# A change to a kernel

A Trainium2 kernel in raw Bass. Each change is traced through the code before it is run; then its result is given, and at the end why.

## The inputs

From the reference program:

~~~python
kernel_name = 'mk_adj_seq_d2_adj_256_106f50'
~~~

The reference program's inputs, by name, type and shape:

~~~text
x: float32 [64, 256, 256]
adj: int32 [64, 256, 256]
L0_gnn_Wq: float32 [256, 256]
L0_gnn_bq: float32 [256]
L0_gnn_Wk: float32 [256, 256]
L0_gnn_bk: float32 [256]
L0_gnn_Wv: float32 [4, 256, 256]
L0_gnn_bv: float32 [4, 256]
L0_gnn_Wo: float32 [256, 256]
L0_gnn_bo: float32 [256]
L0_gnn_W1: float32 [256, 1024]
L0_gnn_b1: float32 [1024]
L0_gnn_W2: float32 [1024, 256]
L0_gnn_b2: float32 [256]
L0_gnn_g1: float32 [256]
L0_gnn_beta1: float32 [256]
L0_gnn_g2: float32 [256]
L0_gnn_beta2: float32 [256]
L1_gnn_Wq: float32 [256, 256]
L1_gnn_Wk: float32 [256, 256]
L1_gnn_Wv: float32 [256, 256]
L1_gnn_Wffn: float32 [256, 512]
L1_gnn_g1: float32 [256]
L1_gnn_b1: float32 [256]
L1_gnn_g2: float32 [256]
L1_gnn_b2: float32 [256]
~~~

## The kernel

This version passes the check below. Parts that the changes do not touch are left out, as marked.

~~~python
import concourse.bass as bass
from concourse import mybir
from contextlib import ExitStack
G, N, D = 64, 256, 256
H = 8
DH = D // H
FF = 1024
P = 128
NT = N // P
KT = D // P
FT = FF // P
GH = P // DH
NG = H // GH
PAIRS = H // 2
CH = 2
NCH = FT // CH
STK = 3 * DH
TALL = STK + 2
SHIFT = P
# ... lines 20 to 25 stand in the diff
STAGED = 4
FIRST = 2
# ... lines 28 to 33 left out
AX = mybir.AxisListType
class Signal:
    def __init__(self, sem, per):
        self.sem, self.per = sem, per
    def at(self, graph, n=None):
        return graph * self.per + (self.per if n is None else n)
# ... lines 40 to 44 left out
def ran(graph, back):
    if Path.general:
        return False
    return not isinstance(graph, int) or 0 <= graph - back < G
def slot(h):
    return h % GH * NG + h // GH
# ... lines 51 to 61 left out
def build(nc, x, xT, adj, adjT, w):
    ctx = ExitStack()
    with ctx:
        out = w["out"]
        def sb(name, shape, dt=F32):
            return ctx.enter_context(nc.sbuf_tensor(name, shape, dt))
        def hilo(name, shape):
            return sb(name + "_hi", shape, F32R), sb(name + "_lo", shape, F32R)
        def sem(name):
            return ctx.enter_context(nc.semaphore(name))
# ... lines 72 to 81 left out
        fold_c = sb("fold_c", [P, 3, KT])
        bv0_c, b2_c, b2_n = fold_c[:, 0], fold_c[:, 1], fold_c[:, 2]
# ... lines 84 to 90 stand in the diff
        power = sb("power", [P, NT])
        eps = sb("eps", [P, NT])
        known = sb("known", [P, 1])
        lowest = sb("lowest", [P, 1])
        bad = sb("bad", [P, 1])
        flag = sb("flag", [1, 1], I32)
        carrier = sb("carrier", [P, 2])
        xt = sb("xt", [P, KT, N])
        xn = sb("xn", [P, NT, D])
        adj_a = sb("adj_a", [P, NT, N], I32)
        rel1 = sb("rel1", [P, NT, N], BF16)
        off_q = sb("off_q", [P, NT, N], BF16)
# ... lines 103 to 106 left out
        stack_r = sb("stack_r", [STK, 2, H, N], F32R)
# ... lines 108 to 110 left out
        leaky_s = sb("leaky_s", [P, SLOTS, 2, NT, N])
        adj_q = sb("adj_q", [P, NT, N], I32)
        low_r = sb("low_r", [P, PAIRS, 2, NT])
# ... lines 114 to 118 left out
        masked_p = probs1, leaky_s[:, 1:3].rearrange("p s k t n -> p (s k) t n")
# ... lines 120 to 124 left out
        act = sb("act", [P, SLOTS, CH, N])
        act_hi, act_lo = hilo("act_r", [P, SLOTS, CH, N])
# ... lines 127 to 135 left out
        rstd = sb("rstd", [P, 4, 2, NT])
        pair = [ctx.enter_context(nc.psum_tensor(f"pair{s}", [P, 2, NT, N], F32)) for s in range(4)]
# ... lines 138 to 144 stand in the diff
        ld_xt, ld_xn, ld_adj_a = sig("ld_xt", 16), sig("ld_xn", 16), sig("ld_adj_a", 16)
        ld_adj_r = sig("ld_adj_r", 16)
        xt_hi_done, xt_split = sig("xt_hi_done"), sig("xt_split")
        rel1_done, off_done = sig("rel1_done"), sig("off_done")
        q_mm, v_mm = sig("q_mm", 2), sig("v_mm", 2)
        qk_hi_done, qk_split, v_done = sig("qk_hi_done", 2), sig("qk_split", 2), sig("v_done", 2)
        stacked_a = [sig(f"stacked_a{h}", 16 * 3) for h in range(GH)]
        sa_mm, mx_a_done, amt_mm = sig("sa_mm", PAIRS), sig("mx_a_done", PAIRS), sig("amt_mm")
        ashift_hi, ashift, ashifted = sig("ashift_hi"), sig("ashift"), sig("ashifted", 32)
        sta_mm, probs_a, probs1_done = sig("sta_mm", PAIRS), sig("probs_a", PAIRS), sig("probs1_done", PAIRS)
# ... lines 155 to 158 left out
        LN_A, LN_M, LN_H, LN_O = range(4)
        ln_stats = [sig(n + "_stats", 2) for n in ln]
        ln_mv = [sig(n + "_mv", 2) for n in ln]
        ln_var = [sig(n + "_var") for n in ln]
        ln_rstd = [sig(n + "_rstd") for n in ln]
        ln_mid = [sig(n + "_mid", 2) for n in ln]
        ln_done = [sig(n + "_done", 2) for n in ln]
        x1t_mm, x1t_hi_done, x1t_split = sig("x1t_mm"), sig("x1t_hi_done"), sig("x1t_split")
        up_mm, act_done, act_hi_done, act_split = (sig("up_mm", NCH), sig("act_done", NCH),
                                                   sig("act_hi_done", NCH), sig("act_split", NCH))
        down_mm, down_part, res_m_done = sig("down_mm"), sig("down_part", NCH - 1), sig("res_m_done")
# ... lines 170 to 172 left out
        stacked_r = [sig(f"stacked_r{h}", 16 * 3) for h in range(GH)]
        sr_mm, low_done, leaky_done, low_r_done = (sig("sr_mm", PAIRS), sig("low_done", PAIRS), sig("leaky_done", PAIRS),
# ... lines 175 to 178 left out
        ffn_mm, ffn_part, x2k_done, stored = sig("ffn_mm"), sig("ffn_part"), sig("x2k_done"), sig("stored", 16)
# ... lines 180 to 187 left out
        ready = sem("ready")
# ... lines 189 to 217 left out
        def _(sp):
# ... lines 219 to 238 left out
            def body(g0, g1, g2, g3):
# ... lines 240 to 243 left out
                if g2 is not None:
                    sp.wait_ge(ashift.sem, ashift.at(g2))
                    for s in range(2):
                        sp.dma_start(stack_a[STK + s:STK + s + 1, 0, :, :].bitcast(F32),
                                     shift_a[32 * s:32 * s + H, :].bitcast(F32)).then_inc(ashifted.sem, 16)
# ... lines 249 to 265 left out
                if g0 is not None:
                    sp.wait_ge(ln_done[LN_O].sem, ln_done[LN_O].at(g0))
                    sp.dma_start(out[g0 - path.general * G].rearrange("(t p) c -> p t c", p=P), result[:]).then_inc(stored.sem, 16)
# ... lines 269 to 294 left out
            sp.wait_ge(stored.sem, stored.at(G - 1))
            sp.wait_ge(flag_ready, 1)
            found = sp.value_load(flag[0:1, 0:1], min_val=0, max_val=P)
            with sp.If(found > 0):
                path.general = True
                with sp.Fori(0, G) as i:
                    graph = i + G
                    sp.wait_ge(stored.sem, stored.before(graph))
# ... lines 303 to 306 left out
                sp.wait_ge(stored.sem, stored.at(2 * G - 1))
                path.general = False
        @block.gpsimd
        def _(pool):
            nc.gpsimd.memset(ident[:], 0.0).then_inc(pool_ready, 1)
# ... lines 312 to 314 left out
            nc.gpsimd.memset(carrier[:], 0.0).then_inc(pool_ready, 1)
# ... lines 316 to 321 left out
            def make_rstd(k, graph):
                nc.gpsimd.tensor_tensor(rstd[:, k, 0, :], mv[:, k, :, 1], eps[:], ALU.add).then_inc(ln_var[k].sem, 1)
# ... lines 324 to 332 left out
            def residual():
                for t in range(NT):
                    last = nc.gpsimd.tensor_tensor(x2k[:, t], x2[:, t], norm[:, LB2], ALU.add)
# ... lines 336 to 347 left out
            def body(g0, g1, g2, g3):
                if g1 is not None:
                    pool.wait_ge(att_hi_done.sem, att_hi_done.at(g1))
                    low(att_lo[:], att[:], att_hi[:]).then_inc(att_split.sem, 1)
                    pool.wait_ge(ln_mv[LN_A].sem, ln_mv[LN_A].at(g1))
                    make_rstd(LN_A, g1)
                    pool.wait_ge(act_hi_done.sem, act_hi_done.at(g1, 1))
                    low(act_lo[:, 0], act[:, 0], act_hi[:, 0]).then_inc(act_split.sem, 1)
                    pool.wait_ge(act_hi_done.sem, act_hi_done.at(g1, 2))
                    low(act_lo[:, 1], act[:, 1], act_hi[:, 1]).then_inc(act_split.sem, 1)
                    pool.wait_ge(act_hi_done.sem, act_hi_done.at(g1, 3))
                    low(act_lo[:, 2], act[:, 2], act_hi[:, 2]).then_inc(act_split.sem, 1)
                    pool.wait_ge(act_hi_done.sem, act_hi_done.at(g1))
                    low(act_lo[:, 0], act[:, 0], act_hi[:, 0]).then_inc(act_split.sem, 1)
                if g3 is not None:
# ... lines 363 to 371 stand in the diff
                    make_rstd(LN_M, g1)
                if g2 is not None:
                    pool.wait_ge(probs_a.sem, probs_a.at(g2, 1))
                    pool.wait_ge(rel1_done.sem, rel1_done.at(g2))
                    masked(0).then_inc(probs1_done.sem, 1)
# ... lines 377 to 383 stand in the diff
                    pool.wait_ge(probs_a.sem, probs_a.at(g2, 3))
                    masked(2).then_inc(probs1_done.sem, 1)
                    pool.wait_ge(probs_a.sem, probs_a.at(g2))
# ... lines 387 to 389 left out
                if g0 is not None:
                    pool.wait_ge(ln_mv[LN_O].sem, ln_mv[LN_O].at(g0))
                    make_rstd(LN_O, g0)
# ... lines 393 to 395 left out
            with pool.If(found > 0):
                path.general = True
                with pool.Fori(0, G) as i:
                    graph = i + G
                    pool.wait_ge(stored.sem, stored.before(graph))
# ... lines 401 to 406 left out
        def _(act_e):
# ... lines 408 to 417 left out
            nc.scalar.activation(b2_n, b2_c, ACT.Copy, scale=-1.0).then_inc(f_neg, 1)
# ... lines 419 to 423 left out
            def low(p, b):
                return nc.scalar.activation(leaky_s[:, p % SLOTS], pair[b][:], ACT.Copy, scale=ALPHA)
            def exp_rows(p):
# ... lines 427 to 433 stand in the diff
                for m in range(NG):
                    last = nc.scalar.activation(qk_hi[:, t, m], bank(b)[:, m], ACT.Identity, bias=col[:, m:m + 1])
                return last
            def gelu(c, b):
                for f in range(CH):
                    t = CH * c + f
                    last = nc.scalar.activation(act[:, c % SLOTS, f], bank(b)[:, f], ACT.Gelu, bias=b1_c[:, t:t + 1])
                return last
            def exp_cols(p, b):
                g, q = p // 2, p % 2
                return nc.scalar.activation(probs[:, g, 2 * q:2 * q + 2], pair[b][:], ACT.Exp, scale=SCALE)
            def body(g0, g1, g2, g3):
                if g0 is not None:
                    act_e.wait_ge(sr_mm.sem, sr_mm.at(g0))
                    low(3, B_RR[3]).then_inc(low_done.sem, 1)
                if g1 is not None:
                    act_e.wait_ge(up_mm.sem, up_mm.at(g1, 1))
                    gelu(0, B_UP[0]).then_inc(act_done.sem, 1)
                    act_e.wait_ge(up_mm.sem, up_mm.at(g1, 2))
                    gelu(1, B_UP[1]).then_inc(act_done.sem, 1)
                    act_e.wait_ge(up_mm.sem, up_mm.at(g1, 3))
                    gelu(2, B_UP[2]).then_inc(act_done.sem, 1)
                if g0 is not None:
                    act_e.wait_ge(turned_mm.sem, turned_mm.at(g0, 2))
                    copy(probs[:, :, 1], pair[B_TN[1]][:]).then_inc(probs_r.sem, 1)
                if g1 is not None:
                    act_e.wait_ge(act_split.sem, act_split.at(g1, 1))
# ... lines 461 to 467 stand in the diff
                    act_e.wait_ge(turned_mm.sem, turned_mm.at(g0, 3))
                    copy(probs[:, :, 2], pair[B_TN[2]][:]).then_inc(probs_r.sem, 1)
                    act_e.wait_ge(turned_mm.sem, turned_mm.at(g0))
                    copy(probs[:, :, 3], pair[B_TN[3]][:]).then_inc(probs_r.sem, 1)
                    act_e.wait_ge(pvr_mm.sem, pvr_mm.at(g0))
                    copy(att[:], bank(B_RV)).then_inc(att_r_done.sem, 1)
                if g2 is not None:
                    act_e.wait_ge(sta_mm.sem, sta_mm.at(g2, 1))
                    exp_cols(0, B_AC[0]).then_inc(probs_a.sem, 1)
                    act_e.wait_ge(sta_mm.sem, sta_mm.at(g2, 2))
                    exp_cols(1, B_AC[1]).then_inc(probs_a.sem, 1)
                if g1 is not None:
                    act_e.wait_ge(x2t_mm.sem, x2t_mm.at(g1))
                    copy(x2t_hi[:], bank(B_X2T)).then_inc(x2t_hi_done.sem, 1)
                if g2 is not None:
                    act_e.wait_ge(sta_mm.sem, sta_mm.at(g2, 3))
                    exp_cols(2, B_AC[2]).then_inc(probs_a.sem, 1)
                    act_e.wait_ge(sta_mm.sem, sta_mm.at(g2))
                    exp_cols(3, B_AC[3]).then_inc(probs_a.sem, 1)
                if g1 is not None:
                    act_e.wait_ge(rq_mm.sem, rq_mm.at(g1, 1))
                    copy(qk_hi[:, 0], bank(B_LQ)).then_inc(rqk_hi_done.sem, 1)
                    act_e.wait_ge(rq_mm.sem, rq_mm.at(g1))
                    copy(qk_hi[:, 1], bank(B_LK)).then_inc(rqk_hi_done.sem, 1)
                if g0 is not None:
                    act_e.wait_ge(n1t_mm.sem, n1t_mm.at(g0))
                    copy(n1t_hi[:], bank(B_N1T)).then_inc(n1t_hi_done.sem, 1)
                if g1 is not None:
                    act_e.wait_ge(rv_mm.sem, rv_mm.at(g1))
                    copy(v_r[:], bank(B_LV)).then_inc(rv_done.sem, 1)
                    act_e.wait_ge(sr_mm.sem, sr_mm.at(g1, 1))
                    low(0, B_RR[0]).then_inc(low_done.sem, 1)
# ... lines 500 to 510 stand in the diff
                    exp_rows(0).then_inc(exp_r_done.sem, 1)
                    act_e.wait_ge(low_r_done.sem, low_r_done.at(g1, 2))
# ... lines 513 to 516 left out
                if g1 is not None:
                    act_e.wait_ge(turned_mm.sem, turned_mm.at(g1, 1))
                    copy(probs[:, :, 0], pair[B_TN[0]][:]).then_inc(probs_r.sem, 1)
                    low(2, B_RR[2]).then_inc(low_done.sem, 1)
                if g3 is not None:
                    act_e.wait_ge(q_mm.sem, q_mm.at(g3))
# ... lines 523 to 532 left out
            with act_e.If(found > 0):
                path.general = True
                with act_e.Fori(0, G) as i:
                    graph = i + G
                    act_e.wait_ge(stored.sem, stored.before(graph))
# ... lines 538 to 540 left out
                    body(graph, None, None, None)
                path.general = False
# ... lines 543 to 549 stand in the diff
                nc.vector.tensor_copy(selr[32 * r:32 * r + 32, :], ident[0:32, c0:c0 + H]).then_inc(ready, 1)
            nc.vector.tensor_copy(stack_a[STK:TALL, 1].rearrange("p h n -> p (h n)"),
                                  ones[STK:TALL, 0:1].broadcast_to([TALL - STK, H * N])).then_inc(ready, 1)
# ... lines 553 to 557 left out
            def other_weights():
                dve.wait_ge(late_loaded, 16 * N_LATE)
                dve.wait_ge(f_done, 2)
                nc.vector.tensor_tensor(norm[:, E1], norm[:, E1], b2_row, ALU.add).then_inc(bias_done, 1)
                nc.vector.tensor_tensor(bias_f[:, 2 * D:], bias_f[:, 2 * D:], wo_row, ALU.add).then_inc(bias_done, 1)
# ... lines 563 to 565 left out
                nc.vector.tensor_tensor(bias_r[32:33, D:], bias_f[:, 2 * D:], bias_r[0:1, D:], ALU.subtract).then_inc(bias_done, 1)
                weights(FIRST_W, STAGES + FIRST_W)
# ... lines 568 to 578 stand in the diff
                                        W["wv"][0][:, :, r * D:(r + 1) * D], ALU.subtract).then_inc(ready, 1)
            def last_weights():
# ... lines 581 to 593 left out
            def statistics(k, src, graph):
# ... lines 595 to 597 left out
                nc.vector.tensor_copy(carrier[:, 0:1], carrier[:, 1:2])
                for t in range(NT):
                    nc.vector.bn_aggr(mv[:, k, t], stats[:, k, t]).then_inc(ln_mv[k].sem, 1)
            def centre(k, src, gain, dst):
                for t in range(NT):
                    nc.vector.scalar_tensor_tensor(dst[:, t], src[:, t], mv[:, k, t, 0:1], norm[:, gain], ALU.subtract,
                                                          ALU.mult).then_inc(ln_mid[k].sem, 1)
            def rescale(k, dst, offset):
                for t in range(NT):
                    nc.vector.scalar_tensor_tensor(dst[:, t], dst[:, t], rstd[:, k, 1, t:t + 1], offset(t),
                                                   ALU.mult, ALU.add).then_inc(ln_done[k].sem, 1)
            def further_terms(attn):
                i = attn - G
                dve.wait_ge(probs1_done.sem, probs1_done.at(attn))
                for k in range(TERMS):
# ... lines 613 to 628 left out
                    else:
# ... lines 630 to 638 left out
                        nc.vector.scalar_tensor_tensor(rel1[:], adj_a[:], 3, rel1[:], ALU.is_gt, ALU.add
                                                       ).then_inc(x_masked.sem, 1)
                dve.wait_ge(x_pv.sem, x_pv.at(i))
# ... lines 642 to 650 stand in the diff
            def biased_low(t, b, col):
                for m in range(NG):
                    last = nc.vector.scalar_tensor_tensor(qk_lo[:, t, m], bank(b)[:, m], col[:, m:m + 1],
                                                          qk_hi[:, t, m], ALU.add, ALU.subtract)
# ... lines 655 to 660 left out
            def body(g0, g1, g2, g3):
# ... lines 662 to 667 left out
                if g1 is not None:
                    dve.wait_ge(down_mm.sem, down_mm.at(g1))
                    nc.vector.tensor_tensor(res[:], bank(B_DN), x1[:], ALU.add).then_inc(res_m_done.sem, 1)
                    dve.wait_ge(res_m_done.sem, res_m_done.at(g1))
                    statistics(LN_M, res, g1)
                if g2 is not None:
# ... lines 674 to 691 stand in the diff
                if g1 is not None:
                    dve.wait_ge(x2t_hi_done.sem, x2t_hi_done.at(g1))
                    lo_part(x2t_lo, B_X2T, x2t_hi).then_inc(x2t_split.sem, 1)
                    dve.wait_ge(ld_adj_r.sem, ld_adj_r.at(g1))
                    nc.vector.tensor_scalar(off_q[:], adj_q[:], 0, NEG, ALU.is_le, ALU.mult).then_inc(off_done.sem, 1)
                if g0 is not None:
                    dve.wait_ge(ln_mv[LN_H].sem, ln_mv[LN_H].at(g0))
                    centre(LN_H, n1, LG1, n1)
                if g2 is not None and not path.general:
                    dve.wait_ge(rel1_done.sem, rel1_done.at(g2))
                    nc.vector.scalar_tensor_tensor(adj_a[:], adj_a[:], 0, rel1[:], ALU.is_equal, ALU.add,
                                                   accum_out=known[:]).then_inc(known_done.sem, 1)
                if g0 is not None:
                    dve.wait_ge(ln_mid[LN_H].sem, ln_mid[LN_H].at(g0))
                    dve.wait_ge(ln_rstd[LN_H].sem, ln_rstd[LN_H].at(g0))
                    rescale(LN_H, n1, row(LB1))
                if g1 is not None:
                    dve.wait_ge(rqk_hi_done.sem, rqk_hi_done.at(g1, 1))
                    nc.vector.tensor_tensor(qk_lo[:, 0], bank(B_LQ), qk_hi[:, 0], ALU.subtract).then_inc(rqk_split.sem, 1)
                    dve.wait_ge(rqk_hi_done.sem, rqk_hi_done.at(g1))
                    nc.vector.tensor_tensor(qk_lo[:, 1], bank(B_LK), qk_hi[:, 1], ALU.subtract).then_inc(rqk_split.sem, 1)
                if g0 is not None:
                    dve.wait_ge(n1t_hi_done.sem, n1t_hi_done.at(g0))
                    lo_part(n1t_lo, B_N1T, n1t_hi).then_inc(n1t_split.sem, 1)
# ... lines 716 to 720 left out
                if g0 is not None:
                    dve.wait_ge(ffn_mm.sem, ffn_mm.at(g0))
                    statistics(LN_O, bank(B_FFN), g0)
                    dve.wait_ge(ln_mv[LN_O].sem, ln_mv[LN_O].at(g0))
                    centre(LN_O, bank(B_FFN), LG2, result)
                if g1 is not None:
                    dve.wait_ge(low_done.sem, low_done.at(g1, 1))
                    leaky(0, B_RR[0]).then_inc(leaky_done.sem, 1)
                if g2 is not None:
                    dve.wait_ge(pv1_mm.sem, pv1_mm.at(g2))
                    dve.wait_ge(rden_a.sem, rden_a.at(g2))
                    nc.vector.tensor_tensor(att[:], bank(B_AO), att[:], ALU.mult).then_inc(att_a.sem, 1)
                    dve.wait_ge(att_a.sem, att_a.at(g2))
# ... lines 734 to 744 stand in the diff
                    nc.vector.tensor_tensor(res[:], bank(B_WO), xn[:], ALU.add).then_inc(res_a_done.sem, 1)
                    dve.wait_ge(res_a_done.sem, res_a_done.at(g2))
# ... lines 747 to 750 left out
                if g2 is not None:
                    dve.wait_ge(ln_mv[LN_A].sem, ln_mv[LN_A].at(g2))
                    centre(LN_A, res, G1, x1)
                    dve.wait_ge(ln_mid[LN_A].sem, ln_mid[LN_A].at(g2))
                    dve.wait_ge(ln_rstd[LN_A].sem, ln_rstd[LN_A].at(g2))
                    rescale(LN_A, x1, row(E1))
                if g1 is not None:
                    dve.wait_ge(low_done.sem, low_done.at(g1, 3))
                    leaky(2, B_RR[2]).then_inc(leaky_done.sem, 1)
# ... lines 760 to 764 left out
                    biased_low(1, B_K, bk_c).then_inc(qk_split.sem, 1)
                if g1 is not None:
# ... lines 767 to 773 stand in the diff
                    rescale(LN_O, result, lambda t: x2k[:, t])
                if g2 is not None:
                    dve.wait_ge(act_done.sem, act_done.at(g2, 1))
# ... lines 777 to 783 stand in the diff
                    dve.wait_ge(act_done.sem, act_done.at(g2, 3))
                    nc.vector.tensor_copy(act_hi[:, 2], act[:, 2]).then_inc(act_hi_done.sem, 1)
                if g3 is not None:
# ... lines 787 to 793 left out
                        weights(STAGES + FIRST_W, n_pieces - 4)
# ... lines 795 to 802 stand in the diff
                if g3 is not None:
# ... lines 804 to 808 left out
                    shift(bank(B_AMT)[0:H, 0, :], shift_a, g3, ashift_hi, ashift)
# ... lines 810 to 817 left out
            with dve.If(found > 0):
                path.general = True
                with dve.Fori(0, G) as i:
                    graph = i + G
                    dve.wait_ge(stored.sem, stored.before(graph))
# ... lines 823 to 828 left out
        def _(pe):
            mm = nc.tensor.matmul
            def products(dst, lhs, rhs, depth, start=True, stop=True, skip=False):
                steps = [(i, j, t) for i, j in ((0, 0), (0, 1), (1, 0)) for t in range(depth)]
                for n, (i, j, t) in enumerate(steps):
                    last = mm(dst, lhs(i, t), rhs(j, t), start=start and n == 0, stop=stop and n == len(steps) - 1,
                              skip_group_check=skip)
                return last
            def add_bias(dst, row, skip=False):
                return mm(dst, onesr[:], row, start=False, stop=True, skip_group_check=skip)
            def cols(pair, m):
                return lambda i, t: pair[i][:, t, m * P:(m + 1) * P]
            def whole(pair):
                return lambda j, t: pair[j][:, t, :]
            def transposed(b, src):
                for k in range(KT):
                    for t in range(NT):
                        last = nc.tensor.transpose(bank(b)[:, k, t * P:(t + 1) * P], src[:, t, k * P:(k + 1) * P], ident[:])
# ... lines 847 to 851 left out
            def values(b, g, v, pr, first, stop):
                for t in range(NT):
                    for h in range(GH):
                        last = mm(bank(b)[h * DH:(h + 1) * DH, g, :], v(t, g * GH + h), pr(h, t),
                                  start=first and t == 0, stop=stop and t == NT - 1, skip_group_check=True)
                return last
            def plain(g):
# ... lines 859 to 870 stand in the diff
                    for t in range(NT):
                        for c in range(NT):
                            last = nc.tensor.transpose(pair[b][:, k, c, t * P:(t + 1) * P],
                                                       leaky_s[:, p % SLOTS, k, t, c * P:(c + 1) * P], ident[:])
# ... lines 875 to 900 left out
            def down(c):
# ... lines 902 to 907 left out
                last.then_inc(down_mm.sem if c == NCH - 1 else down_part.sem, 1)
# ... lines 909 to 921 left out
            def maxima_turned(b):
                for t in range(NT):
                    last = nc.tensor.transpose(bank(b)[0:H, 0, t * P:(t + 1) * P], mx_a[:, t, :], ident[:])
                return last
            def half_ffn(xts, k0, first):
                for t in range(NT):
                    last = products(bank(B_FFN)[:, t], lambda i, k: xts[i][:, k, t * P:(t + 1) * P],
# ... lines 929 to 934 left out
            def further_values(graph):
# ... lines 936 to 938 left out
                for k in range(TERMS):
                    if k < 2:
                        pe.wait_ge(x_ready.sem, x_ready.at(i, 2 * k + 2))
                        for t in range(NT):
                            products(bank(B_X)[:, t], lambda a, c: parts[a][:, c, t * P:(t + 1) * P],
                                     lambda a, c: wx[a][:, 0, c, :], KT, stop=False)
                            last = mm(bank(B_X)[:, t], selr[:, 0:1].broadcast_to([SHIFT, P]), x_shift[:],
# ... lines 946 to 948 left out
                    for g in range(NG):
# ... lines 950 to 956 stand in the diff
            pe.wait_ge(f_neg, 1)
            wo_f, w1_f = staged(FOLD_W[0], pieces[FOLD_W[0]][0]), [staged(i, pieces[i][0]) for i in FOLD_W[1:]]
            mm(bank(B_X)[:, 0, 0:FT], ident[:], b1_c, start=True, stop=False, skip_group_check=True)
            for m in range(FT):
                for k in range(KT):
                    mm(bank(B_X)[:, 0, m:m + 1], w1_f[k][:, 0, m * P:(m + 1) * P], b2_n[:, k:k + 1],
                       start=False, stop=k == KT - 1, skip_group_check=True)
            for k in range(KT):
                last = mm(bank(B_X)[0:1, 1], bv0_c[:, k:k + 1], wo_f[:, k], start=k == 0, stop=k == KT - 1, skip_group_check=True)
            last.then_inc(f_mm, 1)
            pe.wait_ge(f_done, 2)
            pe.wait_ge(w_split, FIRST_W)
# ... lines 969 to 993 stand in the diff
                        pe.wait_ge(res_a_done.sem, res_a_done.at(g1 + 1))
                    pe.wait_ge(exp_r_done.sem, exp_r_done.at(g1, 1))
                    turn(0, B_TN[0]).then_inc(turned_mm.sem, 1)
                if g3 is not None:
                    projection("wk", (xt_hi, xt_lo), B_K).then_inc(q_mm.sem, 1)
                    pe.wait_ge(qk_split.sem, qk_split.at(g3, 1))
                    vee(1, B_V[1]).then_inc(v_mm.sem, 1)
                if g2 is not None:
# ... lines 1002 to 1011 stand in the diff
                    up(0, B_UP[0]).then_inc(up_mm.sem, 1)
                    if ran(g2, -1):
# ... lines 1014 to 1047 stand in the diff
                    down(2)
                if g1 is not None:
                    if ran(g1, -2):
# ... lines 1051 to 1053 left out
                if g3 is not None:
                    pe.wait_ge(mx_a_done.sem, mx_a_done.at(g3))
                    maxima_turned(B_AMT).then_inc(amt_mm.sem, 1)
# ... lines 1057 to 1059 left out
                if g2 is not None:
                    pe.wait_ge(act_split.sem, act_split.at(g2))
                    down(3)
                if g1 is not None:
                    if ran(g1, -2):
                        pe.wait_ge(ashift.sem, ashift.at(g1 + 2))
                    pe.wait_ge(probs_r.sem, probs_r.at(g1))
# ... lines 1067 to 1075 stand in the diff
                    pe.wait_ge(att_r_done.sem, att_r_done.at(g1))
                    transposed(B_HN, att).then_inc(hn_mm.sem, 1)
                if g2 is not None:
                    pe.wait_ge(ln_done[LN_M].sem, ln_done[LN_M].at(g2))
                    transposed(B_X2T, x2).then_inc(x2t_mm.sem, 1)
# ... lines 1081 to 1089 stand in the diff
                    score_cols(3, B_AC[3]).then_inc(sta_mm.sem, 1)
                if g2 is not None:
                    if ran(g2, -1):
                        pe.wait_ge(probs_a.sem, probs_a.at(g2 + 1, 3))
                    pe.wait_ge(x2t_split.sem, x2t_split.at(g2))
                    projection("lq", (x2t_hi, x2t_lo), B_LQ).then_inc(rq_mm.sem, 1)
                    projection("lk", (x2t_hi, x2t_lo), B_LK).then_inc(rq_mm.sem, 1)
                if g1 is not None:
                    if ran(g1, -2):
                        pe.wait_ge(probs_a.sem, probs_a.at(g1 + 2))
                    pe.wait_ge(ln_done[LN_H].sem, ln_done[LN_H].at(g1))
                    transposed(B_N1T, n1).then_inc(n1t_mm.sem, 1)
                if g3 is not None:
                    pe.wait_ge(probs_a.sem, probs_a.at(g3))
# ... lines 1104 to 1106 left out
                    half_ffn((n1t_hi, n1t_lo), 0, False).then_inc(ffn_mm.sem, 1)
                if g2 is not None:
# ... lines 1109 to 1115 stand in the diff
                    pe.wait_ge(probs1_done.sem, probs1_done.at(g3))
                    one(1).then_inc(pv1_mm.sem, 1)
# ... lines 1118 to 1121 left out
            mm(bank(0)[0:1, 0, 0:1], bad[:], ones[:, 0:1], start=True, stop=True).then_inc(bad_mm, 1)
            pe.wait_ge(flag_ready, 1)
            found = pe.value_load(flag[0:1, 0:1], min_val=0, max_val=P)
            with pe.If(found > 0):
                path.general = True
                with pe.Fori(0, G) as i:
                    graph = i + G
                    pe.wait_ge(stored.sem, stored.before(graph))
# ... lines 1130 to 1159 left out
~~~

## The check

Each version is built for the chip and then run in the instruction-level simulator with its race detector on. The run must end, and the outputs must be finite and agree with the reference within bounds. A version can fail by a data race, a semaphore race, a deadlock, NaN or inf, wrong values, a read of memory that it has not written, or a refusal by the build. The simulator fills memory that was never written with NaN and refuses most reads of bytes that still belong to an earlier tile. The race detector takes semaphore waits and drains, with what follows from them, as order. Queue order serves between TensorE's matmuls and transposes, except in the row-tile case below; on another engine it does not order a compute instruction's write after an earlier compute instruction's read, whatever the distance. It also counts as data races, when nothing orders them, two engines on one PSUM bank and 32-partition quadrant, reads included; two matmuls from different row tiles of one tiling mode into one bank and quadrant; and two Pool instructions in which different Q7 cores both read or both write the same 16 partitions, the cores being counted from each operand's start partition. A wait on an engine's compute instruction covers its earlier compute instructions. Most reads of SBUF or PSUM bytes last written under another tensor's name are refused, padding included.

## Change 1, to the kernel above

~~~diff
--- before.py
+++ after.py
@@ -20,6 +20,7 @@
 SLOTS = 3
 EPS = 1e-5
 NEG = -9e15
+FAR = 3e38
 ALPHA = 0.2
 SCALE = float(DH) ** -0.5
 TERMS = 3
@@ -84,7 +85,6 @@
         norm = sb("norm", [P, 8, D])
         G1, E1, G2, E2, LG1, LB1, LG2, LB2 = range(8)
         ident = sb("ident", [P, P])
-        identb = sb("identb", [P, P], BF16)
         ones = sb("ones", [P, P])
         onesr = sb("onesr", [SHIFT, P], F32R)
         selr = sb("selr", [SHIFT, H], F32R)
@@ -138,7 +138,7 @@
         def bank(b):
             return pair[b // 2][:, b % 2]
         B_AO, B_ADEN, B_Q, B_K, B_WO, B_X1T, B_RV, B_HN = 2, 6, 7, 6, 1, 4, 4, 2
-        B_DN, B_N1T, B_FFN, B_AMT, B_X2T, B_LQ, B_LK, B_LV = 1, 1, 3, 4, 1, 4, 7, 7
+        B_N1T, B_DN, B_FFN, B_AMT, B_X2T, B_LQ, B_LK, B_LV = 1, 1, 3, 4, 1, 4, 7, 7
         B_X = 0
         B_V, B_UP = (5, 7), (4, 6, 1, 5)
         B_RR, B_TN, B_AR, B_AC = (0, 2, 1, 0), (0, 1, 1, 3), (3, 1, 2, 3), (2, 3, 2, 0)
@@ -363,9 +363,9 @@
                     pool.wait_ge(xt_hi_done.sem, xt_hi_done.at(g3))
                     low(xt_lo[:], xt[:], xt_hi[:]).then_inc(xt_split.sem, 1)
                 if g0 is not None:
-                    pool.wait_ge(ln_done[LN_M].sem, ln_done[LN_M].at(g0))
                     if ran(g0, 1):
                         pool.wait_ge(ln_done[LN_O].sem, ln_done[LN_O].at(g0 - 1))
+                    pool.wait_ge(ln_done[LN_M].sem, ln_done[LN_M].at(g0))
                     residual().then_inc(x2k_done.sem, 1)
                 if g1 is not None:
                     pool.wait_ge(ln_mv[LN_M].sem, ln_mv[LN_M].at(g1))
@@ -377,7 +377,6 @@
                 if g0 is not None:
                     pool.wait_ge(ln_mv[LN_H].sem, ln_mv[LN_H].at(g0))
                     make_rstd(LN_H, g0)
-                    pool.wait_ge(ln_done[LN_H].sem, ln_done[LN_H].at(g0))
                 if g2 is not None:
                     pool.wait_ge(probs_a.sem, probs_a.at(g2, 2))
                     masked(1).then_inc(probs1_done.sem, 1)
@@ -427,7 +426,7 @@
                 for k in range(2):
                     for t in range(NT):
                         last = nc.scalar.activation(leaky_s[:, p % SLOTS, k, t], leaky_s[:, p % SLOTS, k, t], ACT.Exp,
-                                                    bias=low_r[:, p, k, t:t + 1],
+                                                    scale=-1.0, bias=low_r[:, p, k, t:t + 1],
                                                     accum_out=den_r[:, t, k * GH + p:k * GH + p + 1])
                 return last
             def biased(t, b, col):
@@ -461,7 +460,6 @@
                     act_e.wait_ge(up_mm.sem, up_mm.at(g1))
                     gelu(3, B_UP[3]).then_inc(act_done.sem, 1)
                 if g0 is not None:
-                    act_e.wait_ge(low_r_done.sem, low_r_done.at(g0, 3))
                     exp_rows(2).then_inc(exp_r_done.sem, 1)
                     act_e.wait_ge(low_r_done.sem, low_r_done.at(g0))
                     exp_rows(3).then_inc(exp_r_done.sem, 1)
@@ -500,11 +498,10 @@
                     act_e.wait_ge(sr_mm.sem, sr_mm.at(g1, 2))
                     low(1, B_RR[1]).then_inc(low_done.sem, 1)
                 if g3 is not None:
-                    act_e.wait_ge(q_mm.sem, q_mm.at(g3, 1))
                     if ran(g3, 2):
                         act_e.wait_ge(stacked_r[2].sem, stacked_r[2].at(g3 - 2))
-                    if ran(g3, 2):
                         act_e.wait_ge(stacked_r[3].sem, stacked_r[3].at(g3 - 2))
+                    act_e.wait_ge(q_mm.sem, q_mm.at(g3, 1))
                     biased(0, B_Q, bq_c).then_inc(qk_hi_done.sem, 1)
                 if g1 is not None:
                     act_e.wait_ge(low_r_done.sem, low_r_done.at(g1, 1))
@@ -543,7 +540,6 @@
         @block.vector
         def _(dve):
             dve.wait_ge(pool_ready, 9)
-            nc.vector.tensor_copy(identb[:], ident[:]).then_inc(ready, 1)
             nc.vector.tensor_copy(onesr[:], ones[0:SHIFT, :]).then_inc(ready, 1)
             for r in range(4):
                 c0 = 0 if r < 2 else 32
@@ -568,11 +564,11 @@
             dve.wait_ge(c_loaded, 16 * N_CONST)
             nc.vector.tensor_tensor(bias_f[:, D:2 * D], bias_f[:, D:2 * D], bias_f[:, 0:D], ALU.subtract).then_inc(ready, 1)
             nc.vector.tensor_tensor(v_w[:, 1], v_w[:, 1], v_w[:, 0], ALU.subtract).then_inc(ready, 1)
-            dve.wait_ge(ready, 9)
+            dve.wait_ge(ready, 8)
             nc.vector.tensor_copy(bias_r[0:1, 0:D], bias_f[:, D:2 * D]).then_inc(ready, 1)
             for r in range(2):
                 nc.vector.tensor_copy(W["wv"][0][:, :, r * D:(r + 1) * D], v_w[:, r]).then_inc(ready, 1)
-            dve.wait_ge(ready, 12)
+            dve.wait_ge(ready, 11)
             nc.vector.tensor_tensor(bias_r[32:33, 0:D], bias_f[:, D:2 * D], bias_r[0:1, 0:D], ALU.subtract).then_inc(ready, 1)
             for r in range(2):
                 nc.vector.tensor_tensor(W["wv"][1][:, :, r * D:(r + 1) * D], v_w[:, r],
@@ -642,9 +638,15 @@
             def row(r):
                 return lambda t: norm[:, r]
             def leaky(p, b):
-                return nc.vector.tensor_tensor(leaky_s[:, p % SLOTS], pair[b][:], leaky_s[:, p % SLOTS], ALU.max)
-            def lowest_row(p):
-                return nc.vector.tensor_reduce(low_r[:, p], leaky_s[:, p % SLOTS], AX.X, ALU.max, negate=True)
+                return nc.vector.tensor_tensor(pair[b][:], pair[b][:], leaky_s[:, p % SLOTS], ALU.max)
+            def lowest_row(p, b):
+                nc.vector.tensor_copy(carrier[:, 0:1], carrier[:, 1:2])
+                for k in range(2):
+                    for t in range(NT):
+                        last = nc.vector.tensor_tensor_reduce(leaky_s[:, p % SLOTS, k, t], pair[b][:, k, t], off_q[:, t],
+                                                              op0=ALU.add, op1=ALU.min, scale=-1.0, scalar=FAR,
+                                                              accum_out=low_r[:, p, k, t:t + 1])
+                return last
             def maximum(p, b):
                 return nc.vector.tensor_reduce(mx_a[:, :, p * NG:(p + 1) * NG].rearrange("p t h -> p h t"), pair[b][:],
                                                AX.X, ALU.max)
@@ -674,18 +676,18 @@
                     dve.wait_ge(ld_adj_a.sem, ld_adj_a.at(g2))
                     nc.vector.tensor_scalar(rel1[:], adj_a[:], 1, None, ALU.is_equal).then_inc(rel1_done.sem, 1)
                 if g1 is not None:
-                    dve.wait_ge(ln_mv[LN_M].sem, ln_mv[LN_M].at(g1))
                     if ran(g1, 1):
                         dve.wait_ge(x2k_done.sem, x2k_done.at(g1 - 1))
+                    dve.wait_ge(ln_mv[LN_M].sem, ln_mv[LN_M].at(g1))
                     centre(LN_M, res, G2, x2)
                     dve.wait_ge(ln_mid[LN_M].sem, ln_mid[LN_M].at(g1))
                     dve.wait_ge(ln_rstd[LN_M].sem, ln_rstd[LN_M].at(g1))
                     rescale(LN_M, x2, row(E2))
                 if g0 is not None:
+                    if ran(g0, 1):
+                        dve.wait_ge(stored.sem, stored.at(g0 - 1))
                     dve.wait_ge(hn_mm.sem, hn_mm.at(g0))
                     dve.wait_ge(rden_done.sem, rden_done.at(g0))
-                    if ran(g0, 1):
-                        dve.wait_ge(stored.sem, stored.at(g0 - 1))
                     per_head(B_HN).then_inc(heads_r.sem, 1)
                     dve.wait_ge(heads_r.sem, heads_r.at(g0))
                     statistics(LN_H, n1, g0)
@@ -734,11 +736,11 @@
                     nc.vector.tensor_copy(att_hi[:], att[:]).then_inc(att_hi_done.sem, 1)
                 if g1 is not None:
                     dve.wait_ge(leaky_done.sem, leaky_done.at(g1, 1))
-                    lowest_row(0).then_inc(low_r_done.sem, 1)
+                    lowest_row(0, B_RR[0]).then_inc(low_r_done.sem, 1)
                     dve.wait_ge(low_done.sem, low_done.at(g1, 2))
                     leaky(1, B_RR[1]).then_inc(leaky_done.sem, 1)
                     dve.wait_ge(leaky_done.sem, leaky_done.at(g1, 2))
-                    lowest_row(1).then_inc(low_r_done.sem, 1)
+                    lowest_row(1, B_RR[1]).then_inc(low_r_done.sem, 1)
                 if g2 is not None:
                     dve.wait_ge(ld_xn.sem, ld_xn.at(g2))
                     dve.wait_ge(wo_mm.sem, wo_mm.at(g2))
@@ -767,7 +769,7 @@
                     dve.wait_ge(low_done.sem, low_done.at(g1))
                     leaky(3, B_RR[3]).then_inc(leaky_done.sem, 1)
                     dve.wait_ge(leaky_done.sem, leaky_done.at(g1, 3))
-                    lowest_row(2).then_inc(low_r_done.sem, 1)
+                    lowest_row(2, B_RR[2]).then_inc(low_r_done.sem, 1)
                 if g0 is not None:
                     dve.wait_ge(ln_mid[LN_O].sem, ln_mid[LN_O].at(g0))
                     dve.wait_ge(ln_rstd[LN_O].sem, ln_rstd[LN_O].at(g0))
@@ -777,7 +779,7 @@
                     nc.vector.tensor_copy(act_hi[:, 0], act[:, 0]).then_inc(act_hi_done.sem, 1)
                 if g1 is not None:
                     dve.wait_ge(leaky_done.sem, leaky_done.at(g1))
-                    lowest_row(3).then_inc(low_r_done.sem, 1)
+                    lowest_row(3, B_RR[3]).then_inc(low_r_done.sem, 1)
                 if g2 is not None:
                     dve.wait_ge(act_done.sem, act_done.at(g2, 2))
                     nc.vector.tensor_copy(act_hi[:, 1], act[:, 1]).then_inc(act_hi_done.sem, 1)
@@ -795,8 +797,8 @@
                     dve.wait_ge(sa_mm.sem, sa_mm.at(g3, 3))
                     maximum(2, B_AR[2]).then_inc(mx_a_done.sem, 1)
                 if g2 is not None:
+                    dve.wait_ge(down_part.sem, down_part.at(g2, 1))
                     dve.wait_ge(act_done.sem, act_done.at(g2))
-                    dve.wait_ge(down_part.sem, down_part.at(g2, 1))
                     nc.vector.tensor_copy(act_hi[:, 0], act[:, 0]).then_inc(act_hi_done.sem, 1)
                 if g2 is not None and not path.general:
                     nc.vector.tensor_tensor(lowest[:], lowest[:], known[:], ALU.min).then_inc(lowest_done.sem, 1)
@@ -859,12 +861,11 @@
                 return lambda h, t: probs[:, g, h, t]
             def rows_sum(b, g):
                 return values(b, g, lambda t, h: ones[:, 0:DH], plain(g), g == 0, True)
-            def masked_rows(p, b):
+            def second_rows(p, b):
                 for k, h in enumerate((p, p + GH)):
                     for t in range(NT):
-                        mm(pair[b][:, k, t], stack_r[:, 0, slot(h), t * P:(t + 1) * P], stack_r[:, 1, slot(h), :],
-                           start=t == 0, stop=False, skip_group_check=True)
-                    last = mm(pair[b][:, k], identb[:], off_q[:], start=False, stop=True, skip_group_check=True)
+                        last = mm(pair[b][:, k, t], stack_r[:, 0, slot(h), t * P:(t + 1) * P], stack_r[:, 1, slot(h), :],
+                                  start=t == 0, stop=True, skip_group_check=True)
                 return last
             def turn(p, b):
                 for k in range(2):
@@ -950,7 +951,7 @@
                         pe.wait_ge(x_probs.sem, x_probs.at(i, k * NG + g + 1))
                         values(B_AO, g, lambda t, h: v_r[:, t, h * DH:(h + 1) * DH], lambda h, t: probs1[:, h, t],
                                False, True).then_inc(x_pv.sem, 1)
-            pe.wait_ge(ready, 15)
+            pe.wait_ge(ready, 14)
             for i in FOLD_W:
                 pe.wait_ge(w_loaded[i % STAGES], 16 * (i // STAGES + 1))
             pe.wait_ge(f_loaded, 16 * N_FOLD)
@@ -969,25 +970,27 @@
             def body(g0, g1, g2, g3):
                 if g1 is not None:
                     pe.wait_ge(stacked_r[1].sem, stacked_r[1].at(g1))
-                    masked_rows(1, B_RR[1]).then_inc(sr_mm.sem, 1)
-                if g3 is not None:
-                    pe.wait_ge(xt_split.sem, xt_split.at(g3))
+                    second_rows(1, B_RR[1]).then_inc(sr_mm.sem, 1)
+                if g3 is not None:
                     if ran(g3, 2):
                         pe.wait_ge(rv_done.sem, rv_done.at(g3 - 2))
+                    pe.wait_ge(xt_split.sem, xt_split.at(g3))
                     projection("wq", (xt_hi, xt_lo), B_Q).then_inc(q_mm.sem, 1)
                 if g1 is not None:
+                    if ran(g1, 1):
+                        pe.wait_ge(ln_mid[LN_O].sem, ln_mid[LN_O].at(g1 - 1))
                     if ran(g1, -1):
                         pe.wait_ge(att_a.sem, att_a.at(g1 + 1))
                     pe.wait_ge(stacked_r[2].sem, stacked_r[2].at(g1))
-                    if ran(g1, 1):
-                        pe.wait_ge(ln_mid[LN_O].sem, ln_mid[LN_O].at(g1 - 1))
-                    masked_rows(2, B_RR[2]).then_inc(sr_mm.sem, 1)
-                if g2 is not None:
+                    second_rows(2, B_RR[2]).then_inc(sr_mm.sem, 1)
+                if g2 is not None:
+                    if ran(g2, 1):
+                        pe.wait_ge(low_r_done.sem, low_r_done.at(g2 - 1, 1))
                     pe.wait_ge(att_split.sem, att_split.at(g2))
                     out_projection(B_WO).then_inc(wo_mm.sem, 1)
                 if g3 is not None:
                     if ran(g3, 2):
-                        pe.wait_ge(leaky_done.sem, leaky_done.at(g3 - 2, 2))
+                        pe.wait_ge(low_r_done.sem, low_r_done.at(g3 - 2, 2))
                     vee(0, B_V[0]).then_inc(v_mm.sem, 1)
                 if g1 is not None:
                     if ran(g1, -1):
@@ -1002,10 +1005,10 @@
                     pe.wait_ge(ln_done[LN_A].sem, ln_done[LN_A].at(g2))
                     transposed(B_X1T, x1).then_inc(x1t_mm.sem, 1)
                 if g1 is not None:
+                    pe.wait_ge(stacked_r[3].sem, stacked_r[3].at(g1))
                     pe.wait_ge(probs_r.sem, probs_r.at(g1, 1))
-                    pe.wait_ge(stacked_r[3].sem, stacked_r[3].at(g1))
-                    masked_rows(3, B_RR[3]).then_inc(sr_mm.sem, 1)
-                    pe.wait_ge(leaky_done.sem, leaky_done.at(g1, 3))
+                    second_rows(3, B_RR[3]).then_inc(sr_mm.sem, 1)
+                    pe.wait_ge(low_r_done.sem, low_r_done.at(g1, 3))
                     turn(1, B_TN[1]).then_inc(turned_mm.sem, 1)
                 if g2 is not None:
                     pe.wait_ge(x1t_split.sem, x1t_split.at(g2))
@@ -1014,34 +1017,34 @@
                         pe.wait_ge(qk_split.sem, qk_split.at(g2 + 1))
                     up(1, B_UP[1]).then_inc(up_mm.sem, 1)
                     if ran(g2, 1):
-                        pe.wait_ge(leaky_done.sem, leaky_done.at(g2 - 1))
+                        pe.wait_ge(low_r_done.sem, low_r_done.at(g2 - 1))
                     up(2, B_UP[2]).then_inc(up_mm.sem, 1)
                     up(3, B_UP[3]).then_inc(up_mm.sem, 1)
                 if g3 is not None:
+                    if ran(g3, 1):
+                        pe.wait_ge(act_done.sem, act_done.at(g3 - 1, 2))
                     pe.wait_ge(stacked_a[0].sem, stacked_a[0].at(g3))
                     pe.wait_ge(v_done.sem, v_done.at(g3))
-                    if ran(g3, 1):
-                        pe.wait_ge(act_done.sem, act_done.at(g3 - 1, 2))
                     score_rows(0, B_AR[0]).then_inc(sa_mm.sem, 1)
                 if g2 is not None:
+                    pe.wait_ge(act_split.sem, act_split.at(g2, 1))
                     pe.wait_ge(act_done.sem, act_done.at(g2, 3))
-                    pe.wait_ge(act_split.sem, act_split.at(g2, 1))
                     down(0)
                 if g3 is not None:
-                    pe.wait_ge(stacked_a[1].sem, stacked_a[1].at(g3))
                     if ran(g3, 2):
                         pe.wait_ge(probs_r.sem, probs_r.at(g3 - 2, 2))
+                    pe.wait_ge(stacked_a[1].sem, stacked_a[1].at(g3))
                     score_rows(1, B_AR[1]).then_inc(sa_mm.sem, 1)
-                    pe.wait_ge(stacked_a[2].sem, stacked_a[2].at(g3))
                     if ran(g3, 1):
                         pe.wait_ge(act_done.sem, act_done.at(g3 - 1))
+                    pe.wait_ge(stacked_a[2].sem, stacked_a[2].at(g3))
                     score_rows(2, B_AR[2]).then_inc(sa_mm.sem, 1)
                 if g2 is not None:
                     pe.wait_ge(act_split.sem, act_split.at(g2, 2))
                     down(1)
                 if g3 is not None:
+                    pe.wait_ge(stacked_a[3].sem, stacked_a[3].at(g3))
                     pe.wait_ge(mx_a_done.sem, mx_a_done.at(g3, 1))
-                    pe.wait_ge(stacked_a[3].sem, stacked_a[3].at(g3))
                     score_rows(3, B_AR[3]).then_inc(sa_mm.sem, 1)
                 if g2 is not None:
                     pe.wait_ge(act_split.sem, act_split.at(g2, 3))
@@ -1067,9 +1070,9 @@
                     row_values(B_RV).then_inc(pvr_mm.sem, 1)
                     half_ffn((x2t_hi, x2t_lo), KT, True).then_inc(ffn_part.sem, 1)
                 if g3 is not None:
-                    pe.wait_ge(ashifted.sem, ashifted.at(g3))
                     if ran(g3, 2):
                         pe.wait_ge(att_r_done.sem, att_r_done.at(g3 - 2))
+                    pe.wait_ge(ashifted.sem, ashifted.at(g3))
                     score_cols(0, B_AC[0]).then_inc(sta_mm.sem, 1)
                     score_cols(1, B_AC[1]).then_inc(sta_mm.sem, 1)
                 if g1 is not None:
@@ -1081,9 +1084,9 @@
                 if g3 is not None:
                     pe.wait_ge(probs_a.sem, probs_a.at(g3, 1))
                     score_cols(2, B_AC[2]).then_inc(sta_mm.sem, 1)
-                    pe.wait_ge(probs_a.sem, probs_a.at(g3, 2))
                     if ran(g3, 2):
                         pe.wait_ge(heads_r.sem, heads_r.at(g3 - 2))
+                    pe.wait_ge(probs_a.sem, probs_a.at(g3, 2))
                     both(0).then_inc(pva_mm.sem, 1)
                     if ran(g3, 1):
                         pe.wait_ge(x2t_split.sem, x2t_split.at(g3 - 1))
@@ -1109,7 +1112,7 @@
                     pe.wait_ge(rqk_split.sem, rqk_split.at(g2))
                     row_products(B_LV, (x2t_hi, x2t_lo), "lv").then_inc(rv_mm.sem, 1)
                     pe.wait_ge(stacked_r[0].sem, stacked_r[0].at(g2))
-                    masked_rows(0, B_RR[0]).then_inc(sr_mm.sem, 1)
+                    second_rows(0, B_RR[0]).then_inc(sr_mm.sem, 1)
                 if g3 is not None:
                     pe.wait_ge(probs1_done.sem, probs1_done.at(g3, 2))
                     one(0).then_inc(pv1_mm.sem, 1)
~~~

### Trace

1. Hunks, in the diff's order.
- `FAR = 3e38` is added. `identb` is deleted.
- The bank constants are only reordered: `B_N1T, B_DN` are both 1.
- Pool: waits before `residual()` swap, and the `ln_done[LN_H]` wait is removed.
- ACT: `exp_rows` gains `scale=-1.0`, the `low_r_done` 3 wait before `exp_rows(2)` is removed, and the q_mm wait moves.
- DVE setup: one `ready` increment goes, and thresholds become 8, 11, 14.
- DVE body: `leaky` writes PSUM in place. `lowest_row` becomes a `carrier` copy and four `tensor_tensor_reduce` from PSUM and `off_q` into `leaky_s` and `low_r`.
- PE: `second_rows` drops the mask matmul. `leaky_done` waits become `low_r_done`, one wait is added before `out_projection`, and others are reordered.

2. `ready` count. Printed increments now are onesr 1, selr 4, stack_a 1, bias_f 1, v_w 1, which makes 8 and matches `dve.wait_ge(ready, 8)`. Then bias_r 1 and wv 2 give 11. The last group of 1 + 2 gives 14, and PE waits for 14. Before the change the numbers were 9, 12, 15, so the left-out lines add none. The constants agree.

3. `second_rows` and written-bits. `pair[b][:, k]` is 2*256 fp32, one 2 KiB bank. At t=0 start=True clears that bank's bits and writes columns 0..255. At t=1 start=False finds clear bits and overwrites columns 256..511. Each column has its own product and nothing accumulates. K is STK = 96 rows in both operands, M is 128, and the output is 256 columns. All of the bank is written before `low` reads it. `identb` has no printed reader left.

4. Operand rules. `leaky` has one PSUM input, `pair[b]`, and one SBUF input, and its output is fp32 PSUM, elementwise in place. The Trainium skill's PSUM page allows one PSUM tensor input and a 4-byte write. `tensor_tensor_reduce` reads `pair[b][:, k, t]` [128,256] fp32 and `off_q[:, t]` [128,256] bf16, and writes `leaky_s[:, slot, k, t]` [128,256] with accum [128,1]. Shapes match, and again only one input is PSUM.

5. Arithmetic. Let s = leaky(x) + off. The output is -s, and the accumulator is min(-s) starting from 3e38, which is -max(s). `exp_rows` computes exp(-1 * (-s) + low_r) = exp(s - max). A masked entry holds about -9e15, against an old 0.2 times that; both give exp 0. In an all-masked row each s is the same rounded constant, since the scores vanish beside 9e15 in fp32, so the row is uniform as before. 3e38 is finite in fp32. This reads scale as applied before the reduce; the printed text does not define it otherwise.

6. Is `off_q` ready when DVE reads it? `off_q` is written in the DVE body before `rqk_split` is incremented. PE waits `rqk_split.at(g2)` before `second_rows(0)`. ACT waits `sr_mm` 1 before `low(0)`, and DVE waits `low_done` 1 before `leaky(0)`. That chain puts the write's completion before `lowest_row(0)`.

7. Is the next `off_q` write ordered after `lowest_row(3)` of the graph before? Queue order does not do it. Before the write DVE waits `x2t_hi_done.at(g1)`. ACT reaches that copy only after `act_e.wait_ge(low_r_done.sem, low_r_done.at(g0))` for `exp_rows(3)`, with g0 = g1 - 1. For graph 5, low_r_done reaches 24 from graph 5 before x2t_hi_done of graph 6 can fire. Ordered. In the general loop every graph starts behind `stored.before(graph)`.

8. Same-engine hazards in the new pair of operations. `leaky(p)` reads `leaky_s[p%3]` and writes PSUM; `lowest_row(p)` does the reverse. Each is preceded by `leaky_done.at(g1, p+1)`: 1, 2, 3 and full (4). The write by ACT `low` is behind `low_done`. `low_r[:, p]` is overwritten after the previous graph's `exp_rows(p)`: slot 3, the latest read, precedes the ACT copies and `low` calls of the next graph, on which DVE waits. `carrier` column 0 is never read on a printed line.

9. PSUM release, bank by bank, with `B_RR` = pairs 0, 2, 1, 0.
- Pair 0 (banks 0, 1), p=0: the first later writer is `out_projection` in bank 1. It now waits `low_r_done.at(g2 - 1, 1)`. `turn(0)` waits `exp_r_done` 1, itself behind `low_r_done` 1.
- Pair 2 (banks 4, 5), p=1: `vee(0)` in bank 5 waits `low_r_done.at(g3 - 2, 2)`. `transposed(B_X1T)` in bank 4 waits `ln_done[LN_A]`, which DVE issues after `lowest_row(1)`. That also serves the tail's first body, where g3 is None and g2 is not.
- Pair 1 (banks 2, 3), p=2: `turn(1)` waits `low_r_done.at(g1, 3)`.
- Pair 0, p=3: `up(2)` in bank 1 waits `low_r_done.at(g2 - 1)`. In the tail without g2, the N1T write in bank 1 follows `probs_r.at(g1)`, which follows `exp_rows(3)`.

10. Can the later signals deadlock? For `out_projection`, `lowest_row(0)` needs `att_hi` work and `leaky(0)`; neither needs `wo_mm`. For `turn(1)`, `lowest_row(2)` sits after `leaky(3)`, which needs `sr_mm` 4. `second_rows(3)` is issued just before that wait, and ACT's `low(3)` opens its next body. For `up(2)`, `lowest_row(3)` sits after `act_done.at(g2, 1)`, needing only `up(0)`, already issued. `vee(0)` needs `low_r` 2, from `sr_mm` 2 at the body's head. No cycle shows.

11. Removed ACT wait before `exp_rows(2)`. Just earlier ACT waits `turned_mm.at(g0, 2)`, and PE issued `turn(1)` only after `low_r_done` 3. This holds with g1 absent and in the general loop too, so the removal leaves an order.

12. Removed Pool wait on `ln_done[LN_H]`. The data at risk is `rstd[:, LN_H]`, read by DVE's `rescale(LN_H)`. The next `make_rstd(LN_H)` waits `ln_mv[LN_H]` of the next graph, a DVE instruction after that rescale. `masked(1)` writes what `masked(0)` guards for its own part: `probs_a` of g2 follows `sta_mm` of g2, which PE issues after the previous graph's `one(1)`. Closed.

13. Moved waits. The swaps in Pool, ACT, DVE and PE keep the same wait sets before the same instruction. In PE, `ln_mid`, `att_a` and `stacked_r[2]` all still precede `second_rows(2)`. The two merged `if ran(g3, 2)` blocks keep both waits.

14. Left out: lines 513 to 516 of ACT, presumably with `exp_rows(1)`, and the definitions of some helpers; nothing rests on them beyond the unchanged code. No fault was found. The riskiest new access is DVE's PSUM read in `lowest_row(0)` against `out_projection` in bank 1, closed by `low_r_done.at(g2 - 1, 1)`. The residual doubt is the reduce instruction's scale meaning and acceptance by the build. The forecast is a pass.

Verdict before the run: it passes the check (chance of passing: 83 in 100).

### Result

The version failed with a data race.

~~~text
RaceCondition: Single-core race (core 0)
WRITE(carrier) without proper synchronization with prior op WRITE(carrier) which is DVE instruction #6837, but this WRITE is only synchronized with DVE instructions through #6836.
Prior Instruction I-2607 : DVE TensorCopy wait:S[leaky_done]>=255 out=[dt.float32@carrier_set:[[2, 128], [1, 1]]] in=[dt.float32@carrier_set+1:[[2, 128], [1, 1]]] 
Current Instruction I-2617 : DVE TensorCopy wait:S[leaky_done]>=256 out=[dt.float32@carrier_set:[[2, 128], [1, 1]]] in=[dt.float32@carrier_set+1:[[2, 128], [1, 1]]] 
~~~

## Trying a fix

Both writes are the `carrier` copy that the change put into `lowest_row`. At four counts per graph, `leaky_done` 255 is 63*4 + 3, so the prior copy opens `lowest_row(2)` of graph 63; 256 is the full count, so the current one opens `lowest_row(3)`. DVE issues `leaky(3)`, then waits for 255 and issues `lowest_row(2)`. The count 256 therefore comes from `leaky(3)`, #6836, which stands before the prior copy, #6837. With a g2, `act_done.at(g2, 1)` supplied the order, through `turn(1)` behind `low_r_done` 3 and then `up(0)`; with graph 63 as g1 there is no g2. The repair here makes `lowest_row(3)` wait for `lowest_row(2)` itself: `low_r_done` 3. The other printed `carrier` copies each follow a wait on a later DVE instruction than the copy before.

~~~diff
--- before.py
+++ after.py
@@ -779,4 +779,5 @@
                     nc.vector.tensor_copy(act_hi[:, 0], act[:, 0]).then_inc(act_hi_done.sem, 1)
                 if g1 is not None:
+                    dve.wait_ge(low_r_done.sem, low_r_done.at(g1, 3))
                     dve.wait_ge(leaky_done.sem, leaky_done.at(g1))
                     lowest_row(3, B_RR[3]).then_inc(low_r_done.sem, 1)
~~~

The wait on `low_r_done` 3 covers the last reduce of `lowest_row(2)` and the `carrier` copy before it, with or without g2 and in the general loop. Its increment is already issued on the same queue, so no deadlock arises, and no count changes. What remains is whatever the stop at graph 63 hid: a race in the last body, or wrong values if the reduce applies `scale` otherwise than assumed. The race detector accepted the earlier graphs, so a pass is likely. Chance of passing: 85 in 100.

The patched version passed the check.

The run confirms that the added wait closes the race and that the check finds no second fault behind it; the patched version was not run on a chip. The patch adds the order that was missing and keeps all of the change. Both copies write the same value, so by the printed code the new order changes no output. The old `leaky_done.at(g1)` wait before `lowest_row(3)` is now redundant, since `low_r_done` 3 comes from behind `leaky(3)` on DVE.

## Why change 1 failed

The rule is the check's: on DVE, queue order is no order, so two writes of one column need a wait, direct or through other waits, that reaches the first of them or a later DVE compute instruction, or else a drain. A wait on an engine's compute instruction covers that instruction and its earlier compute instructions, but not its later ones.

Before the change `lowest_row` did not write `carrier`, so the pair had nothing to order.

Both copies take column 1, set by the `carrier` memset to 0.0, and no printed line reads column 0. By the code, either write order leaves the same bytes.

The trace in hindsight. Step 8 went wrong. It closed the carrier with "`carrier` column 0 is never read on a printed line". That answers a stale read, but not a write after a write, which the check also counts.

The `leaky_done` waits that the same step lists do order each `lowest_row(p)` after its own `leaky(p)`. The step did not ask whether they also order one `lowest_row` after the one before, and the fourth increment comes from `leaky(3)`, which is issued before `lowest_row(2)`. Step 14's "No fault was found" falls with it. Step 10 noted that `lowest_row(2)` sits after `leaky(3)`, but used it only for deadlock.

The tail, where graph 63 is g1 and there is no g2, was traced for PSUM banks in step 9 and not for the carrier. The recounted `ready` sums of step 2 and the 24 in step 7 hold.

To carry over. When a helper gains a write to a fixed scratch column, check each pair of consecutive writes of it for a drain, or for a wait, direct or through other waits, on the first write or on a compute instruction that the same engine issues after it, also in the last trips, where another stage's waits vanish; a column that nobody reads still races under this check.
